# A change to a kernel

A Trainium2 kernel in raw Bass. Each change is traced through the code before it is run; then its result is given, and at the end why.

## The inputs

From the reference program:

~~~python
kernel_name = 'mk_prb_d1_jaxref_r4_2d4126'
~~~

The reference program's inputs, by name, type and shape:

~~~text
L0_attn_x: float32 [8, 512, 256]
L0_attn_W_q: float32 [256, 256]
L0_attn_b_q: float32 [256]
L0_attn_W_k: float32 [256, 256]
L0_attn_b_k: float32 [256]
L0_attn_W_v: float32 [256, 256]
L0_attn_b_v: float32 [256]
L0_attn_W_o: float32 [256, 256]
L0_attn_b_o: float32 [256]
L0_attn_rel_k_table: float32 [5, 16]
L0_attn_rel_v_table: float32 [5, 16]
L0_ffn_W_r: float32 [256, 256]
L0_ffn_W_k: float32 [256, 256]
L0_ffn_W_v: float32 [256, 256]
L0_ffn_mu_r: float32 [256]
L0_ffn_mu_k: float32 [256]
~~~

## The kernel

This version passes the check below. Parts that the changes do not touch are left out, as marked.

~~~python
from contextlib import ExitStack
import numpy as np
import concourse.bass as bass
from concourse import mybir
F32 = mybir.dt.float32
F16 = mybir.dt.float16
F32R = mybir.dt.float32r
I32 = mybir.dt.int32
ALU = mybir.AluOpType
ACT = mybir.ActivationFunctionType
P = 128
HEADS, HD = 16, 16
CH = 2
GROUP = 4
STEPS = 8
SLOTS = 8
LEAD = 3
SCALE = 0.25
M_UNIT = 64.0
TWO_UNITS = float(np.full(2, M_UNIT, np.float16).view(np.float32)[0])
MASKED = -1e30
HIGH_BITS = -4096
EPS = 1e-5
ROOT_GUESS = 0x5F3759DF
NEWTON = 3
KEY_AT = [768, 0, 512, 384]
HEAD_COLS = 1280
FILLS = [
# ... lines 29 to 34 left out
FILL_SLOT = {0: 0, 1: 1, 3: 2, 4: 3, 6: 4}
MAX_BANK = [n % 3 for n in range(STEPS * SLOTS - 1)] + [1]
JOBS = [
# ... lines 38 to 66 left out
BANK_OF = {(what, which): bank for what, which, _, _, bank, _ in JOBS}
class Batch:
    def __init__(self, offset, register=None):
        self.offset, self.register = offset, register
    def __add__(self, n):
        return Batch(self.offset + n, self.register)
    def __sub__(self, n):
        return self + -n
    @property
    def parity(self):
        return self.offset % 2
    def real(self, batches):
        return self.register is not None or 0 <= self.offset < batches
    def is_first(self, offset):
        return self.register is None and self.offset == offset
    def index(self):
        return self.offset if self.register is None else self.register * 2 + self.offset
class Count:
    def __init__(self, sem, n, first, unit=1):
        self.sem, self.n, self.first, self.unit = sem, n, first, unit
    def after(self, it, pos):
        fixed = (self.n * (it.offset - self.first[0]) + pos - self.first[1] + 1) * self.unit
        if it.register is None:
            return self.sem, max(fixed, 0)
        assert fixed > 0, "an event before the first, in the loop"
        return self.sem, it.register * (2 * self.n * self.unit) + fixed
    def happened(self, it, pos):
        return it.register is not None or (it.offset, pos) >= self.first
def rwkv_attention_block(nc, x, W_q, b_q, W_k, b_k, W_v, b_v, W_o, b_o, rel_k, rel_v, W_r, W_fk, W_fv,
                         mu_r, mu_k, out):
    BATCHES, SEQ, E = x.shape
    TB = SEQ // P
    NG = HEADS // GROUP
# ... lines 100 to 102 left out
    with ExitStack() as ctx:
        def sb(name, shape, dt=F32):
            return ctx.enter_context(nc.sbuf_tensor(name, shape, dt))
        def sem(name):
            return ctx.enter_context(nc.semaphore(name))
# ... lines 108 to 130 left out
        dx = sb("dx", [P, CH, SEQ])
        xr = sb("xr", [P, CH, SEQ])
        xk = dx
        x_high, x_low = (sb(n, [P, CH, SEQ], F32R) for n in ("x_high", "x_low"))
        cut = sb("cut", [P, SEQ])
# ... lines 136 to 169 left out
        split_q = [nc.dram_tensor(f"split_q{c}", (2 * P, SEQ), F16, kind="Internal").ap() for c in range(CH)]
        split_k = [nc.dram_tensor(f"split_k{c}", (2 * P, SEQ), F16, kind="Internal").ap() for c in range(CH)]
        bank = [ctx.enter_context(nc.psum_tensor(f"bank{i}", [P, 512], F32)) for i in range(8)]
        max_bank, fill_bank, o_bank, spare = bank[0:3], bank[3:5], bank[5], bank[6:8]
        weights_in = [sem(f"w_{n}_in") for n in ("q", "k", "v", "o", "ffn")]
        rows_in = sem("rows_in")
        consts_ready, vconsts_ready, turned_weights, cols_made = (
            sem(n) for n in ("consts_ready", "vconsts_ready", "turned_weights", "cols_made"))
        weights_taken, cols_taken, rows_ready, zeros_ready, w_halved = (
            sem(n) for n in ("weights_taken", "cols_taken", "rows_ready", "zeros_ready", "w_halved"))
        pool_waited, dve_waited, sp_waited = sem("pool_waited"), sem("dve_waited"), sem("sp_waited")
        def count(name, n, first, unit=1):
            return Count(sem(name), n, first, unit)
# ... lines 183 to 188 left out
        xf_stored = count("xf_stored", 2, (-1, 0))
# ... lines 190 to 196 left out
        split_stored = [count(f"split_stored{c}", 4, (-1, 0), 16) for c in range(CH)]
        stack_loaded = [count(f"stack_loaded{g}", 6, (0 if g == 3 else -1, 0), 16) for g in range(NG)]
        pairs_summed = count("pairs_summed", 1, (-1, 0))
        pairs_taken = count("pairs_taken", 1, (-1, 0))
# ... lines 201 to 207 left out
        x_halved = count("x_halved", 2, (-1, 0))
        x_high_made = count("x_high_made", 2, (-1, 0))
        xk_high_made = count("xk_high_made", 2, (-1, 0))
        x_rested = count("x_rested", 2, (-1, 0))
# ... lines 212 to 230 left out
        m_copied = count("m_copied", 4, (-1, 3))
        m_row = [count(f"m_row{g}", 1, (-1 if g == 0 else 0, 0), 16) for g in range(NG)]
        scored = count("scored", 40, (0, 0))
        probs_made = count("probs_made", 40, (0, 0))
        probs_masked = count("probs_masked", 32, (0, 0))
        o_added = count("o_added", 4, (0, 1))
        o_taken = count("o_taken", 4, (0, 2))
# ... lines 238 to 250 left out
        def spare_free(job, it):
            n, at, bank = job - 1, it, JOBS[job][4]
            while True:
                if n < 0:
                    n, at = n + len(JOBS), at - 1
                what, _, ahead, pos, b, _ = JOBS[n]
                if b == bank and (at.offset < -1 or (at + ahead).real(BATCHES)):
                    return last_read[what].after(at, pos)
                n -= 1
        def iterations(eng, body):
            for b in (-2, -1, 0):
                body(Batch(b))
            with eng.Fori(0, 3) as i:
                body(Batch(1, i))
                body(Batch(2, i))
            for b in (7, 8):
                body(Batch(b))
        def has_ln(it):
            return it.register is not None or it.offset <= 6
        def max_target(it, s):
            return (it, s + LEAD) if s + LEAD < STEPS else (it + 1, s + LEAD - STEPS)
        def max_back(n):
            back = 1
            while MAX_BANK[n - back] != MAX_BANK[n]:
                back += 1
            return back
        SETTLE = {1: (0, 1), 3: (0, 2), 5: (0, 3), 7: (1, 0)}
        TAIL = {0: (-1, 2), 2: (-1, 3), 4: (0, 0), 6: (0, 1)}
        TAKE = (5, 21, 38, 51)
        BAND = {1: (-1, 3), 3: (0, 0), 5: (0, 1), 7: (0, 2)}
# ... lines 281 to 283 left out
        def _(sp):
            def load_weights():
                for n, (src, dst) in enumerate(((W_q, w_whole[0]), (W_k, w_whole[1]), (W_v, w_v), (W_o, w_o))):
                    sp.dma_start(dst[:, :, :], src.rearrange("(c p) n -> p c n", p=P)).then_inc(weights_in[n], 16)
                for n, src in enumerate((W_r, W_fk, W_fv)):
                    sp.dma_start(probs[0][:, n, 0:CH * E].rearrange("p (c n) -> p c n", c=CH),
                                 src.rearrange("(c p) n -> p c n", p=P)).then_inc(weights_in[4], 16)
            def load_stack(it, g):
                c, half = g // 2, g % 2
# ... lines 293 to 306 left out
            def store_split(it, c):
                for n, (src, dst, half, ready) in enumerate((
                        (qh, split_q, 0, q_taken), (ql, split_q, 1, q_low),
                        (kh, split_k, 0, k_high), (kl, split_k, 1, k_low))):
                    if n == 0 and (it.register is not None or it.offset >= 0):
                        for g in (2 * c, 2 * c + 1):
                            sp.wait_ge(*stack_loaded[g].after(it if g == 3 else it - 1, 5))
                            sp.sem_inc(sp_waited, 1)
                    sp.wait_ge(*ready.after(it, c))
                    sp.dma_start(dst[c].rearrange("(h l e) t -> h l e t", l=2, e=HD)[:, half, :, :],
                                 src[:, c, :]).then_inc(split_stored[c].sem, 16)
            def body(it):
# ... lines 319 to 321 left out
                if has_ln(it):
# ... lines 323 to 327 left out
                    ahead = it + 2
                    where = ahead.offset if it.register is None else ahead.index() % BATCHES
                    sp.dma_start(x_nat[it.parity][:, :, :], x_rows[bass.ds(where, 1)].rearrange("o p t e -> p (o t) e")
                                 if it.register is not None else x_rows[where]).then_inc(x_loaded.sem, 16)
                if it.is_first(-2):
                    load_weights()
# ... lines 334 to 340 left out
                if late.real(BATCHES):
                    for j in range(2):
                        sp.wait_ge(*summed.after(it, j))
                        at = late.index()
                        dst = (out_rows[bass.ds(at, 1)].rearrange("o p t e -> p (o t) e")
                               if it.register is not None else out_rows[at])
                        sp.dma_start(dst[:, 2 * j:2 * j + 2, :], w_sum[late.parity][:, 2 * j:2 * j + 2, :]).then_inc(out_stored[j].sem, 16)
                if nxt.real(BATCHES):
                    sp.wait_ge(*v_taken.after(it, 1))
# ... lines 350 to 357 left out
            for j in range(2):
                sp.wait_ge(*out_stored[j].after(Batch(BATCHES), 0))
        @block.gpsimd
        def _(pool):
# ... lines 362 to 386 left out
            def split_q_low(it, c):
                pool.wait_ge(*q_taken.after(it, c))
                pool.wait_ge(*split_stored[c].after(it - 1, 3))
                nc.gpsimd.tensor_tensor(ql[:, c, :], qf[:, c, :], qh[:, c, :], ALU.subtract).then_inc(q_low.sem, 1)
            def split_k_low(it, c):
                pool.wait_ge(*k_high.after(it, c))
                pool.wait_ge(*split_stored[c].after(it - 1, 3))
                nc.gpsimd.tensor_tensor(kl[:, c, :], kf[:, c, :], kh[:, c, :], ALU.subtract).then_inc(k_low.sem, 1)
            def body(it):
                nxt = it + 1
                for s in range(STEPS):
                    if s == 0 and nxt.real(BATCHES):
                        for c in range(CH):
                            pool.wait_ge(*x_high_made.after(it, c))
                            nc.gpsimd.tensor_tensor(x_low[:, c, :], xf[:, c, 1:SEQ + 1], x_high[:, c, :].bitcast(F32),
                                                    ALU.subtract).then_inc(x_rested.sem, 1)
# ... lines 403 to 417 left out
                    if it.real(BATCHES):
                        g, i0 = s // 2, 2 * (s % 2)
                        pr = probs[g % 2][:, i0:i0 + 2, :]
                        for j, f in ((0, 2), (1, 3), (3, 3), (2, 4)):
                            pool.wait_ge(*probs_made.after(it, 5 * s + f))
                            pool.sem_inc(pool_waited, 1)
                            width = P if j == TB - 1 else P + 1
                            part = pr[:, :, KEY_AT[j]:KEY_AT[j] + width]
                            nc.gpsimd.affine_select(out=part, in_=part, compare_op=ALU.is_ge, fill=0.0, base=-2,
                                                    pattern=[[0, 2], [1, width]],
                                                    channel_multiplier=-1).then_inc(probs_masked.sem, 1)
                    if s == 1 and nxt.real(BATCHES):
                        split_q_low(it, 0)
# ... lines 431 to 440 left out
                    if s == 4 and nxt.real(BATCHES):
                        for c in range(CH):
                            pool.wait_ge(*xk_high_made.after(it, c))
                            nc.gpsimd.tensor_tensor(x_low[:, c, :], xk[:, c, :], x_high[:, c, :].bitcast(F32),
                                                    ALU.subtract).then_inc(xk_rested.sem, 1)
                    if s in BAND and (it + BAND[s][0]).real(BATCHES):
# ... lines 447 to 482 left out
        def _(act):
# ... lines 484 to 491 left out
            def take_weights():
                for n, dst in enumerate((w_rT, w_whole[2], w_fvT)):
                    act.wait_ge(turned_weights, n + 1)
                    nc.scalar.activation(dst[:, :, :], bank[3 + n][:, :].rearrange("p (c n) -> p c n", c=CH),
                                         ACT.Copy, scale=0.5 if dst is w_fvT else 1.0).then_inc(weights_taken, 1)
            def take_cols():
                act.wait_ge(cols_made, 1)
                nc.scalar.activation(cols[:, :, :], o_bank[:, 0:12].rearrange("p (a c) -> p a c", c=CH),
                                     ACT.Copy).then_inc(cols_taken, 1)
                act.wait_ge(cols_taken, 1)
            def take_gate(it, j):
                act.wait_ge(*gate_made.after(it, j))
                act.wait_ge(*ffn_added.after(it if j else it - 1, 1 - j))
                nc.scalar.activation(gate[:, 2 * j:2 * j + 2, :],
                                     spare[BANK_OF["gate", j]][:, :].rearrange("p (t n) -> p t n", t=2),
                                     ACT.Tanh, scale=0.5).then_inc(gate_taken.sem, 1)
            def body(it):
                nxt, late = it + 1, it - 1
                for s in range(STEPS):
                    for k in range(SLOTS):
                        n = SLOTS * s + k
                        if k == 0 and s in TAIL and (it + TAIL[s][0]).real(BATCHES):
                            at, g = it + TAIL[s][0], TAIL[s][1]
                            act.wait_ge(*o_added.after(at, g + 1))
                            act.wait_ge(*heads_turned.after(at, g + 1))
                            nc.scalar.activation(oT[:, :], o_bank[:, :], ACT.Copy).then_inc(o_taken.sem, 1)
                        if n == 5 and it.is_first(-1):
                            take_cols()
                        if n == 27 and it.is_first(-1):
                            take_weights()
                        if n in (1, 4) and nxt.real(BATCHES):
                            c = n // 4
                            act.wait_ge(*xn_turned.after(it, c))
                            act.wait_ge(*v_made.after(late, 1))
                            act.wait_ge(*mixed.after(late, 3))
                            nc.scalar.activation(xf[:, c, 1:SEQ + 1], spare[BANK_OF["xf", c]][:, :],
                                                 ACT.Copy).then_inc(xf_stored.sem, 1)
                        if n in (3, 7, 35, 37) and nxt.real(BATCHES):
                            c = (n % 32) // 5
                            halved, done = (x_halved, x_high_made) if n < 8 else (xk_halved, xk_high_made)
                            act.wait_ge(*halved.after(it, c))
                            act.wait_ge(*(ffn_k_made.after(late, 1) if n < 8 else k_made.after(it, 1)))
                            nc.scalar.activation(x_high[:, c, :], cut[:, :],
                                                 ACT.Copy).then_inc(done.sem, 1)
                        if s in SETTLE and n == {1: 12, 3: 26, 5: 42, 7: 59}[s] and (it + SETTLE[s][0]).real(BATCHES):
                            at, g = it + SETTLE[s][0], SETTLE[s][1]
                            act.wait_ge(*m_turned.after(at, g - 1))
                            before = (at, g - 1) if g else (at - 1, 3)
                            act.wait_ge(*m_row[before[1]].after(before[0] - (before[1] == 0), 0))
                            nc.scalar.activation(mT[:, :], spare[BANK_OF["m", g]][0:HEADS, 0:P // 2].bitcast(F16),
                                                 ACT.Copy).then_inc(m_copied.sem, 1)
                            act.wait_ge(*m_copied.after(at, g - 1))
                            act.dma_start(q_stack[g][64:65, :, :].rearrange("p h (t q) -> p (h t) q", q=P),
                                          mT[:, :]).then_inc(m_row[g].sem, 16)
                        if n in (12, 20) and nxt.real(BATCHES):
                            c = n // 20
                            src = spare[BANK_OF["q", c]]
                            act.wait_ge(*q_made.after(it, c))
                            act.wait_ge(*k_taken.after(late, c))
                            act.wait_ge(*split_stored[c].after(late, 3))
                            nc.scalar.activation(qf[:, c, :], src[:, :], ACT.Identity, bias=cols[:, 0, c:c + 1])
                            nc.scalar.activation(qh[:, c, :], src[:, :], ACT.Identity,
                                                 bias=cols[:, 0, c:c + 1]).then_inc(q_taken.sem, 1)
                        if n in (16, 24) and nxt.real(BATCHES):
                            c = n // 24
                            src = spare[BANK_OF["k", c]]
                            act.wait_ge(*k_made.after(it, c))
                            act.wait_ge(*k_taken.after(late, c))
                            act.wait_ge(*split_stored[c].after(late, 3))
                            nc.scalar.activation(kf[:, c, :], src[:, :], ACT.Identity, bias=cols[:, 1, c:c + 1])
# ... lines 562 to 600 left out
                                    if late.real(BATCHES):
                                        act.wait_ge(*o_made.after(it, 1))
                                nc.scalar.activation(xn[:, t, :], x_nat[it.parity][:, t, :], ACT.Identity,
                                                     bias=neg_mean[:, t:t + 1]).then_inc(centred.sem, 1)
                            if n > 44:
                                t = n - 45
                                act.wait_ge(*centred.after(it, t))
                                last = nc.scalar.activation(xn[:, t, :], xn[:, t, :], ACT.Copy, scale=rstd[:, t:t + 1])
                                if t == TB - 1:
                                    last.then_inc(xn_made.sem, 1)
                        if n == 57 and nxt.real(BATCHES):
                            take_gate(it, 0)
                        if k in FILL_SLOT and it.real(BATCHES):
                            f, g, i0 = FILL_SLOT[k], s // 2, 2 * (s % 2)
                            b, parts = (5 * s + f) % 2, FILLS[f]
                            act.wait_ge(*scored.after(it, 5 * s + f))
                            if f == 0 and s % 2 == 0:
                                act.wait_ge(*o_added.after(it, g - 1))
                            if f == 4:
                                dst = probs[g % 2][:, i0:i0 + 2, KEY_AT[2]:KEY_AT[2] + 256]
                                src = fill_bank[b][:, :].rearrange("p (h w) -> p h w", h=2)
                            else:
                                h, j, _ = parts[0]
                                dst = probs[g % 2][:, i0 + h, KEY_AT[j]:KEY_AT[j] + 512]
                                src = fill_bank[b][:, :]
                            nc.scalar.activation(dst, src, ACT.Exp, scale=SCALE).then_inc(probs_made.sem, 1)
                if nxt.real(BATCHES):
                    take_gate(it, 1)
            iterations(act, body)
        @block.vector
        def _(dve):
            def start_setup():
                dve.wait_ge(rows_in, 8 * 16)
                per_head = "p (h d) -> p h d"
                first_rel = rel_row[:, 0, :].unsqueeze(1).to_broadcast([1, HEADS, HD])
                nc.vector.tensor_tensor(rows[0:1, 1, :].rearrange(per_head, d=HD),
                                        b_k_row[:, :].rearrange(per_head, d=HD), first_rel, ALU.add)
                for n, r in ((2, 2), (3, 1)):
                    nc.vector.tensor_tensor(rows[0:1, n, :].rearrange(per_head, d=HD),
                                            rel_row[:, r, :].unsqueeze(1).to_broadcast([1, HEADS, HD]), first_rel,
                                            ALU.subtract)
                nc.vector.tensor_scalar(rows[0:1, 4:6, :], mu_rows[:, :, :], -1.0, 1.0, ALU.mult,
                                        ALU.add).then_inc(rows_ready, 1)
                for r in range(3):
                    wide = lambda n: rel_v_all[:, n, :].unsqueeze(1).to_broadcast([P, HEADS, HD])
                    first = wide(2) if r == 2 else b_v_all[:, :].rearrange(per_head, d=HD)
                    nc.vector.tensor_tensor(v_bias[:, r, :].rearrange(per_head, d=HD), first, wide(r % 2),
                                            ALU.subtract if r == 2 else ALU.add).then_inc(vconsts_ready, 1)
            def halve_weights(n):
                whole, high, low = w_whole[n], w_high[n], w_low[n]
                part = cut[:, :].rearrange("p (c n) -> p c n", c=CH)
                nc.vector.tensor_scalar(part.bitcast(I32), whole[:, :, :].bitcast(I32), HIGH_BITS, None,
                                        ALU.bitwise_and).then_inc(w_halved, 1)
                dve.wait_ge(w_halved, 3 * n + 1)
                nc.vector.tensor_copy(high[:, :, :], part).then_inc(w_halved, 1)
                dve.wait_ge(w_halved, 3 * n + 2)
                nc.vector.tensor_tensor(low[:, :, :], whole[:, :, :], high[:, :, :].bitcast(F32),
                                        ALU.subtract).then_inc(w_halved, 1)
            def halve_x(it, c, src, made, done):
                dve.wait_ge(*(x_high_made if made is xf_stored else xk_high_made).after(it, c - 1))
                if made is xf_stored:
                    dve.wait_ge(*xf_stored.after(it, c))
                else:
                    dve.wait_ge(*mixed.after(it, 2 + c))
                nc.vector.tensor_scalar(cut[:, :].bitcast(I32), src.bitcast(I32), HIGH_BITS, None,
                                        ALU.bitwise_and).then_inc(done.sem, 1)
            def finish_setup():
                dve.wait_ge(vconsts_ready, 3)
                dve.wait_ge(consts_ready, 15)
                dve.wait_ge(cols_taken, 1)
            def take_heads(it, s):
                at, g = it + TAIL[s][0], TAIL[s][1]
                src = spare[BANK_OF["heads", g]][:, :].rearrange("p (t h d) -> p t h d", t=TB, h=GROUP)
                dve.wait_ge(*heads_turned.after(at, g + 2))
                dve.wait_ge(*band_values.after(at, g + 1))
                dve.wait_ge(*y_made.after(at, g + 1))
                nc.vector.tensor_tensor(denom[:, :, :], src[:, :, :, HD],
                                        band_sum[:, :, :].rearrange("p h t -> p t h"),
                                        ALU.add).then_inc(head_step.sem, 1)
                nc.vector.tensor_tensor(num[:, :, :, :], src[:, :, :, 0:HD], band_v[:, :, :, :],
                                        ALU.add).then_inc(heads_taken.sem, 1)
            def invert(it, s):
                at, g = it + TAIL[s][0], TAIL[s][1]
                dve.wait_ge(*head_step.after(at, 2 * g + 4))
                nc.vector.reciprocal(inv[:, :, :], denom[:, :, :]).then_inc(head_step.sem, 1)
            def normalise(it, s):
                at, g = it + TAIL[s][0], TAIL[s][1]
                dve.wait_ge(*heads_taken.after(at, g + 2))
                dve.wait_ge(*head_step.after(at, 2 * g + 5))
                nc.vector.tensor_tensor(y[:, :, GROUP * g * HD:GROUP * (g + 1) * HD].rearrange("p t (h d) -> p t h d", d=HD),
                                        num[:, :, :, :], inv[:, :, :].unsqueeze(3).to_broadcast([P, TB, GROUP, HD]),
                                        ALU.mult).then_inc(y_made.sem, 1)
            def root_step_at(it, n):
                bits = mybir.dt.int32
                dve.wait_ge(*(root_step.after(it, n - 1) if n else ln_aggr.after(it, 0)))
                if n == 0:
                    nc.vector.tensor_scalar(neg_mean[:, :], mean_var[:, :, 0], -1.0, None, ALU.mult)
# ... lines 698 to 706 left out
                elif n % 3 == 1:
                    made = nc.vector.tensor_tensor(root_b[:, :], root_a[:, :], var_eps[:, :], ALU.mult)
                else:
                    made = nc.vector.scalar_tensor_tensor(rstd[:, :], root_b[:, :], 1.5, rstd[:, :], ALU.add, ALU.mult)
                made.then_inc(root_step.sem, 1)
# ... lines 712 to 714 left out
            def settle_max(it, s):
                at, g = it + SETTLE[s][0], SETTLE[s][1]
                apart = beside[:, :, GROUP * g:GROUP * (g + 1)].rearrange("p t h -> p h t")
                dve.wait_ge(*max_taken.after(at, 8 * (2 * g + 1 - LEAD) + 7))
                if g == 0:
                    dve.wait_ge(*beside_made.after(at - 1, 2))
                nc.vector.scalar_tensor_tensor(m16[g][:, :, :], mx[g][:, :, :], -1.0 / M_UNIT, apart,
                                               ALU.mult, ALU.min).then_inc(m_rounded.sem, 1)
            def prepare_band(it, n):
                scores = band[(it + 1).parity]
                if n == 0:
                    dve.wait_ge(*band_taken.after(it, 0))
                    made = nc.vector.memset(scores[0:1, 0, 1, :], MASKED)
                elif n == 1:
                    dve.wait_ge(*beside_made.after(it, 0))
                    made = nc.vector.tensor_tensor(beside[:, :, :], scores[:, :, 0, :], scores[:, :, 1, :], ALU.max)
                else:
                    dve.wait_ge(*beside_made.after(it, 1))
                    made = nc.vector.tensor_scalar(beside[:, :, :], beside[:, :, :], -1.0 / M_UNIT, None, ALU.mult)
                made.then_inc(beside_made.sem, 1)
            def shift_band(it, s):
                at, g = it + SETTLE[s][0], SETTLE[s][1]
                pair = band[at.parity][:, :, :, GROUP * g:GROUP * (g + 1)]
                dve.wait_ge(*m_rounded.after(at, g - 1))
                dve.wait_ge(*band_exped.after(at - 1, g - 1))
                for n in range(2):
                    last = nc.vector.scalar_tensor_tensor(band_arg[g][:, n], m16[g][:, :, :], M_UNIT,
                                                          pair[:, :, n, :].rearrange("p t h -> p h t"),
                                                          ALU.mult, ALU.add)
                last.then_inc(band_shifted.sem, 1)
            def body(it):
                nxt, late = it + 1, it - 1
                for s in range(STEPS):
                    for k in range(SLOTS):
                        n = SLOTS * s + k
                        if it.is_first(-1):
                            if n == 0:
                                start_setup()
                                for w in range(2):
                                    dve.wait_ge(weights_in[w], 16)
                                    halve_weights(w)
                            if n == 29:
                                dve.wait_ge(weights_taken, 2)
                                halve_weights(2)
                            if n == 10:
                                finish_setup()
                        for part, lag in ((take_heads, 0), (invert, 1), (normalise, 2)):
                            begun = (n - lag) // SLOTS
                            if n - lag in TAKE and (it + TAIL[begun][0]).real(BATCHES):
                                part(it, begun)
                        if s in SETTLE and k < 2 and (it + SETTLE[s][0]).real(BATCHES):
                            (settle_max, shift_band)[k](it, s)
                        if n in (9, 62) and (it + n // 62).real(BATCHES):
                            at, j, pos = (it, 1, 0) if n == 9 else (nxt, 0, 1)
                            dve.wait_ge(*ffn_v_made.after(it, pos))
                            dve.wait_ge(*gate_taken.after(at - 1, j))
                            half = gate[:, 2 * j:2 * j + 2, :]
                            nc.vector.scalar_tensor_tensor(half, half, 1.0,
                                                           spare[BANK_OF["ffn_v", j]][:, :].rearrange("p (t n) -> p t n", t=2),
                                                           ALU.add, ALU.mult).then_inc(ffn_v_taken.sem, 1)
                        if n in (18, 19, 26, 27) and nxt.real(BATCHES):
                            c, part = (n - 18) // 8, (n - 18) % 8
                            if part == 0:
                                dve.wait_ge(*k_high.after(it, c))
                                dve.wait_ge(*q_taken.after(it, c))
                                dve.wait_ge(*pairs_summed.after(late, 0))
                                dve.wait_ge(*v_shifted.after(late, 2))
                                nc.vector.scalar_tensor_tensor(band_prod[:, 0, c, :], kf[:, c, :], cols[:, 2, c:c + 1],
                                                               qf[:, c, :], ALU.add, ALU.mult)
                            else:
                                nc.vector.scalar_tensor_tensor(band_prod[:, 1, c, 1:SEQ], kf[:, c, 0:SEQ - 1],
                                                               cols[:, 3, c:c + 1], qf[:, c, 1:SEQ],
                                                               ALU.add, ALU.mult).then_inc(k_taken.sem, 1)
                        if n in (2, 6) and nxt.real(BATCHES):
                            c = n // 6
                            halve_x(it, c, xf[:, c, 1:SEQ + 1], xf_stored, x_halved)
                        if n in (34, 35) and nxt.real(BATCHES):
                            c = n - 34
                            halve_x(it, c, xk[:, c, :], None, xk_halved)
                        if n in (13, 15, 20, 24) and nxt.real(BATCHES):
                            c = (13, 15, 20, 24).index(n) % 2
                            dst, row = (xr, 4) if n < 20 else (xk, 5)
                            dve.wait_ge(*dx_made.after(it, c))
                            if n >= 20:
                                dve.wait_ge(*mixed.after(it, c))
                            nc.vector.scalar_tensor_tensor(dst[:, c, :], dx[:, c, :], cols[:, row, c:c + 1],
                                                           xf[:, c, 1:SEQ + 1], ALU.mult,
                                                           ALU.add).then_inc(mixed.sem, 1)
                        if n in (31, 32, 46, 47) and nxt.real(BATCHES):
                            j, r = (n - 31) // 15, (n - 31) % 15
                            src = spare[BANK_OF["v", j]][:, :].rearrange("p (t h d) -> p t h d", t=2, h=HEADS)
                            if r == 0:
                                dve.wait_ge(*v_made.after(it, j))
                            if n == 31:
                                dve.wait_ge(*pairs_summed.after(it, 0))
                            ts = slice(2 * j, 2 * j + 2)
                            dst = (v0[nxt.parity][:, ts, :, 0:HD],
                                   v_next[:, ts, :].rearrange("p t (h d) -> p t h d", d=HD))[r]
                            bias = v_bias[:, r, :].rearrange("p (h d) -> p h d", d=HD).unsqueeze(1)
                            last = nc.vector.tensor_tensor(dst, src, bias.to_broadcast([P, 2, HEADS, HD]), ALU.add)
                            if r == 1:
                                last.then_inc(v_taken.sem, 1)
                        if n in (40, 44) and late.real(BATCHES):
                            j = (n - 40) // 4
                            dve.wait_ge(*o_made.after(it, j))
                            dve.wait_ge(*ffn_added.after(late, 0))
                            w = w_sum[late.parity][:, 2 * j:2 * j + 2, :]
                            nc.vector.tensor_tensor(w, w,
                                                    spare[BANK_OF["o", j]][:, :].rearrange("p (t n) -> p t n", t=2),
                                                    ALU.add).then_inc(summed.sem, 1)
                        if n in (49, 55) and nxt.real(BATCHES):
                            c = (n - 49) // 6
                            dve.wait_ge(*relu_made.after(it, c))
                            nc.vector.scalar_tensor_tensor(ffn_act[:, c, :], spare[BANK_OF["ffn_k", c]][:, :], 0.0,
                                                           ffn_act[:, c, :], ALU.max, ALU.mult).then_inc(ffn_k_taken.sem, 1)
                        if n in (10, 11, 12, 14) and has_ln(it):
                            t = (10, 11, 12, 14).index(n)
                            if t == 0:
                                dve.wait_ge(*x_loaded.after(it, 0))
# ... lines 834 to 860 left out
        def _(pe):
            def turn_weights():
                pe.wait_ge(weights_in[4], 3 * 16)
                pe.wait_ge(cols_taken, 1)
                for n in range(3):
                    for ci in range(CH):
                        for di in range(CH):
                            at = E * di + P * ci
                            last = nc.tensor.transpose(bank[3 + n][:, E * ci + P * di:E * ci + P * (di + 1)],
                                                       probs[0][:, n, at:at + P], ident[:, :])
                    last.then_inc(turned_weights, 1)
            def turn_rows():
                pe.wait_ge(rows_ready, 1)
                for r in range(6):
                    for c in range(CH):
                        last = nc.tensor.matmul(o_bank[:, CH * r + c:CH * r + c + 1], rows[0:1, r, P * c:P * (c + 1)],
                                                one[:, :], start=True, stop=True)
                last.then_inc(cols_made, 1)
            def wait_for_setup(n):
# ... lines 880 to 887 left out
                if n == 26:
                    turn_weights()
                    pe.wait_ge(weights_in[2], 16)
                    pe.wait_ge(weights_in[3], 16)
                if n == 40:
                    pe.wait_ge(zeros_ready, 2 * NG)
# ... lines 894 to 897 left out
            def spare_work(it, job, n):
                what, which, ahead, pos, b, parts = JOBS[job]
                of, late, dst = it + ahead, it - 1, spare[b]
                token_blocks = dict(v=(w_v, xf, 1, v_made), o=(w_o, yT, 0, o_made), gate=(w_rT, xr, 0, gate_made),
                                    ffn_v=(w_fvT, ffn_act, 0, ffn_v_made))
                channel_blocks = dict(q=(0, q_made), k=(1, k_made), ffn_k=(2, ffn_k_made))
                if n == 0:
                    pe.wait_ge(*spare_free(job, it))
                if what in token_blocks:
                    if n == 0:
                        if what == "o":
                            pe.wait_ge(*yT_stored.after(it, 1))
                        if what == "ffn_v":
                            pe.wait_ge(*ffn_k_taken.after(it if which == 0 else late, 1))
                        if what == "gate":
                            pe.wait_ge(*mixed.after(it, 1))
# ... lines 914 to 917 left out
                    at = first + P * (2 * which + t)
                    last = nc.tensor.matmul(dst[:, E * t:E * (t + 1)], src[:, ci, at:at + P], weights[:, ci, :],
                                            start=(ci == 0), stop=(ci == CH - 1))
                    if n == 3:
                        last.then_inc(done.sem, 1)
                elif what in channel_blocks:
                    if n == 0:
                        pe.wait_ge(*(xk_rested if what == "ffn_k" else x_rested).after(it, 1))
                    w, done = channel_blocks[what]
                    ci, pair = n // 3, n % 3
                    weights = (w_high, w_high, w_low)[pair][w]
                    src = (x_high, x_low, x_high)[pair]
                    last = nc.tensor.matmul(dst[:, :], weights[:, ci, P * which:P * (which + 1)],
                                            src[:, ci, :], start=(n == 0), stop=(n == 3 * CH - 1))
                    if n == 3 * CH - 1:
                        last.then_inc(done.sem, 1)
                elif what == "heads":
                    pe.wait_ge(*o_taken.after(of, which + 2))
                    for t in range(TB):
                        last = nc.tensor.transpose(dst[:, P * t:P * (t + 1)], oT[:, P * t:P * (t + 1)], ident[:, :])
                    last.then_inc(heads_turned.sem, 1)
                elif what == "m":
                    pe.wait_ge(*m_rounded.after(of, which - 1))
                    nc.tensor.transpose(dst[0:HEADS, 0:P // 2].bitcast(F16),
                                        m16[which][:, :, :].rearrange("p h t -> p (h t)"),
                                        ident16[:, :]).then_inc(m_turned.sem, 1)
                elif what == "xf":
                    pe.wait_ge(*xn_made.after(late, 0))
                    for t in range(TB):
                        last = nc.tensor.transpose(dst[:, P * t:P * (t + 1)], xn[:, t, P * which:P * (which + 1)], ident[:, :])
                    last.then_inc(xn_turned.sem, 1)
                elif what == "yT":
                    pe.wait_ge(*y_made.after(late, 5))
                    for t in range(TB):
                        last = nc.tensor.transpose(dst[:, P * t:P * (t + 1)], y[:, t, P * which:P * (which + 1)], ident[:, :])
                    last.then_inc(y_turned.sem, 1)
                elif what == "pairs":
                    pe.wait_ge(*k_taken.after(it, 1))
                    for a in range(2):
                        for c in range(CH):
                            at = 32 * (2 * a + c)
                            last = nc.tensor.matmul(dst[at:at + 32, :], head_ones[:, :], band_prod[:, a, c, :],
                                                    start=True, stop=True, skip_group_check=True)
                    last.then_inc(pairs_summed.sem, 1)
                elif what == "band":
                    pe.wait_ge(*pairs_taken.after(it, 0))
                    for t in range(TB):
                        last = nc.tensor.transpose(dst[:, P * t:P * (t + 1)], pair_rows[:, P * t:P * (t + 1)], ident[:, :])
                    last.then_inc(band_turned.sem, 1)
            def body(it):
                for s in range(STEPS):
                    for k in range(SLOTS):
                        if it.is_first(-1):
                            wait_for_setup(8 * s + k)
                        at, pair = max_target(it, s)
                        if at.real(BATCHES):
                            g, i, qb = pair // 2, 2 * (pair % 2) + k // 4, TB - 1 - k % 4
                            if pair % 2 == 0 and k == 0:
                                pe.wait_ge(*stack_loaded[g].after(at if g == 3 else at - 1, 5))
                            pe.wait_ge(*max_taken.after(it, 8 * s + k - max_back(8 * s + k)))
                            nc.tensor.matmul(max_bank[MAX_BANK[8 * s + k]][:, 0:P * (qb + 1)], q_stack[g][:, i, P * qb:P * (qb + 1)],
                                             k_stack[g][:, i, 0:P * (qb + 1)], start=True,
                                             stop=True).then_inc(max_scored.sem, 1)
                        if k in FILL_SLOT and it.real(BATCHES):
                            f, g, i0 = FILL_SLOT[k], s // 2, 2 * (s % 2)
                            b, parts = (5 * s + f) % 2, FILLS[f]
                            if f == 0 and s % 2 == 0:
                                pe.wait_ge(*m_row[g].after(it - 1 if g == 0 else it, 0))
                            pe.wait_ge(*probs_made.after(it, 5 * s + f - 2))
                            for h, j, col in parts:
                                last = nc.tensor.matmul(fill_bank[b][:, col:col + SEQ - P * j],
                                                        k_stack[g][:, i0 + h, P * j:P * (j + 1)],
                                                        q_stack[g][:, i0 + h, P * j:SEQ], start=True, stop=True)
                            last.then_inc(scored.sem, 1)
                        at = it if s >= 2 else it - 1
                        if k in (2, 5) and at.real(BATCHES):
                            g = (s - 2) // 2 % NG
                            j = 2 * (s % 2) + (k - 2) // 3
                            if j == 0:
                                pe.wait_ge(*probs_masked.after(at, 8 * g + 7))
                                pe.wait_ge(*o_taken.after(at, g + 1))
                                if g == 0:
                                    pe.wait_ge(*v_taken.after(at - 1, 1))
                            for i in range(GROUP):
                                last = nc.tensor.matmul(o_bank[32 * i:32 * (i + 1), P * j:SEQ],
                                                        v0[at.parity][:, j, GROUP * g + i, :],
                                                        probs[g % 2][:, i, KEY_AT[j]:KEY_AT[j] + SEQ - P * j],
                                                        start=(j == 0), stop=(j == TB - 1), skip_group_check=True)
                            if j == TB - 1:
                                last.then_inc(o_added.sem, 1)
                        for job, (_, _, ahead, _, _, slots) in enumerate(JOBS):
                            if (it + ahead).real(BATCHES):
                                for part, slot in enumerate(slots):
                                    if slot == 8 * s + k:
                                        spare_work(it, job, part)
            iterations(pe, body)
_INS = ["L0_attn_x", "L0_attn_W_q", "L0_attn_b_q", "L0_attn_W_k", "L0_attn_b_k", "L0_attn_W_v", "L0_attn_b_v",
        "L0_attn_W_o", "L0_attn_b_o", "L0_attn_rel_k_table", "L0_attn_rel_v_table", "L0_ffn_W_r", "L0_ffn_W_k",
        "L0_ffn_W_v", "L0_ffn_mu_r", "L0_ffn_mu_k"]
def kernel(**inputs):
    import numpy as _np
    import concourse.bacc as _bacc
    from concourse import mybir as _mybir
    from concourse.bass_utils import run_bass_kernel_spmd as _run
    nc = _bacc.Bacc("TRN2", target_bir_lowering=False, num_devices=1, dynamic_dma_scratch_size=4096)
    arrays, args = {}, []
    for name in _INS:
        a = _np.ascontiguousarray(inputs[name])
        arrays[f"in_{name}_dram"] = a
        args.append(nc.dram_tensor(f"in_{name}_dram", a.shape, _mybir.dt.from_np(a.dtype), kind="ExternalInput").ap())
    shape = inputs["L0_attn_x"].shape
    args.append(nc.dram_tensor("out_0_dram", shape, _mybir.dt.float32, kind="ExternalOutput").ap())
# ... lines 1030 to 1033 left out
~~~

## The check

Each version is built for the chip and then run in the instruction-level simulator with its race detector on. The run must end, and the outputs must be finite and agree with the reference within bounds. A version can fail by a data race, a semaphore race, a deadlock, NaN or inf, wrong values, a read of memory that it has not written, or a refusal by the build. The simulator fills memory that was never written with NaN and refuses most reads of bytes that still belong to an earlier tile.

## Change 1, to the kernel above

~~~diff
--- before.py
+++ after.py
@@ -526,8 +526,8 @@
                             act.wait_ge(*mixed.after(late, 3))
                             nc.scalar.activation(xf[:, c, 1:SEQ + 1], spare[BANK_OF["xf", c]][:, :],
                                                  ACT.Copy).then_inc(xf_stored.sem, 1)
-                        if n in (3, 7, 35, 37) and nxt.real(BATCHES):
-                            c = (n % 32) // 5
+                        if n in (3, 6, 35, 37) and nxt.real(BATCHES):
+                            c = int(n in (6, 37))
                             halved, done = (x_halved, x_high_made) if n < 8 else (xk_halved, xk_high_made)
                             act.wait_ge(*halved.after(it, c))
                             act.wait_ge(*(ffn_k_made.after(late, 1) if n < 8 else k_made.after(it, 1)))
@@ -629,7 +629,7 @@
             iterations(act, body)
         @block.vector
         def _(dve):
-            def start_setup():
+            def make_rows():
                 dve.wait_ge(rows_in, 8 * 16)
                 per_head = "p (h d) -> p h d"
                 first_rel = rel_row[:, 0, :].unsqueeze(1).to_broadcast([1, HEADS, HD])
@@ -641,6 +641,8 @@
                                             ALU.subtract)
                 nc.vector.tensor_scalar(rows[0:1, 4:6, :], mu_rows[:, :, :], -1.0, 1.0, ALU.mult,
                                         ALU.add).then_inc(rows_ready, 1)
+            def add_value_biases():
+                per_head = "p (h d) -> p h d"
                 for r in range(3):
                     wide = lambda n: rel_v_all[:, n, :].unsqueeze(1).to_broadcast([P, HEADS, HD])
                     first = wide(2) if r == 2 else b_v_all[:, :].rearrange(per_head, d=HD)
@@ -648,6 +650,8 @@
                                             ALU.subtract if r == 2 else ALU.add).then_inc(vconsts_ready, 1)
             def halve_weights(n):
                 whole, high, low = w_whole[n], w_high[n], w_low[n]
+                if n > 0:
+                    dve.wait_ge(*x_high_made.after(Batch(-1), n - 1))
                 part = cut[:, :].rearrange("p (c n) -> p c n", c=CH)
                 nc.vector.tensor_scalar(part.bitcast(I32), whole[:, :, :].bitcast(I32), HIGH_BITS, None,
                                         ALU.bitwise_and).then_inc(w_halved, 1)
@@ -749,10 +753,14 @@
                         n = SLOTS * s + k
                         if it.is_first(-1):
                             if n == 0:
-                                start_setup()
-                                for w in range(2):
-                                    dve.wait_ge(weights_in[w], 16)
-                                    halve_weights(w)
+                                dve.wait_ge(weights_in[0], 16)
+                                halve_weights(0)
+                                make_rows()
+                            if n == 4:
+                                dve.wait_ge(weights_in[1], 16)
+                                halve_weights(1)
+                            if n == 9:
+                                add_value_biases()
                             if n == 29:
                                 dve.wait_ge(weights_taken, 2)
                                 halve_weights(2)
@@ -785,17 +793,17 @@
                                 nc.vector.scalar_tensor_tensor(band_prod[:, 1, c, 1:SEQ], kf[:, c, 0:SEQ - 1],
                                                                cols[:, 3, c:c + 1], qf[:, c, 1:SEQ],
                                                                ALU.add, ALU.mult).then_inc(k_taken.sem, 1)
-                        if n in (2, 6) and nxt.real(BATCHES):
-                            c = n // 6
+                        if n in (2, 5) and nxt.real(BATCHES):
+                            c = n // 5
                             halve_x(it, c, xf[:, c, 1:SEQ + 1], xf_stored, x_halved)
                         if n in (34, 35) and nxt.real(BATCHES):
                             c = n - 34
                             halve_x(it, c, xk[:, c, :], None, xk_halved)
-                        if n in (13, 15, 20, 24) and nxt.real(BATCHES):
-                            c = (13, 15, 20, 24).index(n) % 2
-                            dst, row = (xr, 4) if n < 20 else (xk, 5)
+                        if n in (13, 15, 28, 30) and nxt.real(BATCHES):
+                            c = (13, 15, 28, 30).index(n) % 2
+                            dst, row = (xr, 4) if n < 28 else (xk, 5)
                             dve.wait_ge(*dx_made.after(it, c))
-                            if n >= 20:
+                            if n >= 28:
                                 dve.wait_ge(*mixed.after(it, c))
                             nc.vector.scalar_tensor_tensor(dst[:, c, :], dx[:, c, :], cols[:, row, c:c + 1],
                                                            xf[:, c, 1:SEQ + 1], ALU.mult,
@@ -993,8 +1001,9 @@
                         if k in (2, 5) and at.real(BATCHES):
                             g = (s - 2) // 2 % NG
                             j = 2 * (s % 2) + (k - 2) // 3
+                            if j < TB - 1:
+                                pe.wait_ge(*probs_masked.after(at, 8 * g + (4, 5, 7)[j]))
                             if j == 0:
-                                pe.wait_ge(*probs_masked.after(at, 8 * g + 7))
                                 pe.wait_ge(*o_taken.after(at, g + 1))
                                 if g == 0:
                                     pe.wait_ge(*v_taken.after(at - 1, 1))
~~~

### Trace

1. Hunks in order.
 - ACT: x_high slots go from n = 3, 7 to 3, 6, with `c = int(n in (6, 37))`; touches `cut`, `x_high`, `x_high_made`, `xk_high_made`.
 - DVE: `start_setup` is split into `make_rows` (`rows`, `rows_ready`) and `add_value_biases` (`v_bias`, `vconsts_ready`).
 - DVE: `halve_weights(n > 0)` gains a wait on `x_high_made`; touches `cut`, `w_halved`.
 - DVE: setup is spread over n = 0, 4, 9, 29.
 - DVE: the second x halving moves from n = 6 to 5; xk mixing moves from 20, 24 to 28, 30 (`mixed`, `dx`/`xk`).
 - PE: the single `probs_masked` wait at 8g+7 becomes waits at 8g+4, 8g+5, 8g+7 for j = 0, 1, 2.

2. ACT index. n = 3 gives c 0, 6 gives 1, 35 gives 0, 37 gives 1. The old formula gave 0, 1, 0, 1 for 3, 7, 35, 37. `halved` and `done` still select on n < 8. The order of increments of `x_high_made` is unchanged.

3. `cut` during it = -1, by hand. `x_high_made` has n = 2, first (-1, 0), so `after(Batch(-1), 0)` is 1 and position 1 is 2.
 - DVE n=0: `halve_weights(0)` writes `cut`, and waits w_halved 1 before the copy and 2 before the subtract. The copy out of `cut` is therefore complete.
 - DVE n=2: `halve_x` c=0 waits x_high_made 0 and xf_stored 1, then overwrites `cut`; x_halved becomes 1.
 - ACT n=3 reads `cut`; x_high_made becomes 1.
 - DVE n=4: does `halve_weights(1)` overwrite what ACT is reading? `dve.wait_ge(*x_high_made.after(Batch(-1), n - 1))` asks for 1, so that read is done. It then waits w_halved 4 and 5.
 - DVE n=5: `halve_x` c=1 waits x_high_made 1 and xf_stored 2. The weight copy out of `cut` was finished at w_halved 5.
 - ACT n=6 reads; x_high_made becomes 2.
 - DVE n=29: `halve_weights(2)` asks for 2, then w_halved 7 and 8.
 - DVE n=34: `halve_x` for xk writes after w_halved 8.
 Every reader of `cut` is waited for before its next writer.

4. Can these waits close a circle? DVE n=2 needs ACT n=1; ACT n=3 needs DVE n=2; DVE n=4 needs ACT n=3; DVE n=5 needs ACT n=4; ACT n=6 needs DVE n=5. ACT n=5, `take_cols`, needs PE's `cols_made`, which needs `rows_ready`, and `make_rows` now runs at DVE n=0, before any wait on ACT. ACT n=1 and n=4 need PE's xf transposes. The slots in JOBS and part of `wait_for_setup` are left out. A PE wait there for w_halved 6 ahead of the first xf transpose would be circular, since DVE n=4 now follows ACT n=3; no printed line shows such a wait.

5. Do the q and k matmuls still see finished weights? PE waits `x_rested.after(it, 1)`, which Pool increments after x_high_made 2, which ACT increments after x_halved 2, made at DVE n=5. Weight set 1 is issued at n=4, before that, and the Trainium skill's PSUM page states that the VectorE queue is strict FIFO. The printed chain therefore keeps both weight sets ahead of the matmuls. For ffn_k the same chain runs through xk: n=29 precedes n=34 and 35.

6. The split setup. `add_value_biases` carries no wait of its own. Its inputs `b_v_all` and `rel_v_all` were covered by `dve.wait_ge(rows_in, 8 * 16)`, which is now in `make_rows` at n=0 on the same queue, earlier than n=9. `per_head` is defined again in the new function. `finish_setup` at n=10 waits vconsts_ready 3, after the n=9 increments, so it cannot starve. `v_bias` is first used in the printed lines by DVE at n=31.

7. Steady trip, it = 1 of the loop. DVE n=5 runs `take_heads` first, then `halve_x`; before, it ran `take_heads`, `invert`, `halve_x`. So `halve_x` waits on less of DVE's own work. ACT n=6 now takes x_high before its Exp f=4 (k=6) rather than after. Does PE need that Exp in order to deliver what DVE n=5 waits for? Fill f at PE waits for `5 * s + f - 2`: slot 6 needs f=2 (ACT n=3), slot 8 needs f=3 (ACT n=4), and slot 9 is the first to need f=4. So PE runs through slot 8 without it. ACT's own xf at n=4 already precedes Exp f=3, which slot 8 needs, so the xf transpose must lie at slot 7 or earlier in the passing order too. The max chain agrees: slot 7 needs max_taken 4 (back 3), and DVE has dealt with n up to 4 before n=5 if its reductions go slot by slot; those lines are left out. The heads transpose for n=5 waits o_taken from ACT n=0, and its slot is left out. No circle appears.
 Across iterations, `cut` was last read by ACT n=37; xf_stored comes from a later ACT instruction in a strict FIFO queue, so `halve_x` at n=2 is ordered after that read.

8. xk mixing. Indices 13, 15, 28, 30 give c = 0, 1, 0, 1, and the positions of `mixed` stay 0, 1 (xr), 2, 3 (xk). `xk = dx` is written in place: n=28 and n=30 wait `mixed.after(it, c)`, so xr's read of `dx` is done. Readers: `halve_x` at 34, 35 waits `mixed.after(it, 2 + c)`, still later than 30; Pool reads `xk` at s=4 after xk_high_made from ACT 35, 37, which follows those halvings. `xf`, read by DVE until n=30, is overwritten by ACT next trip only after `mixed.after(late, 3)`. At it=-1 the halving at n=29 sits between the two mixes; it waits weights_taken 2 from ACT n=27, whose PE source at n=26 waits for no xk result in the printed lines. Some of Pool's lines are left out.

9. PE's probs waits. Pool masks each s in the order j = 0, 1, 3, 2, one increment each. For group g, s=2g gives positions 8g+0..3 and s=2g+1 gives 8g+4 (j=0), 8g+5 (j=1), 8g+6 (j=3), 8g+7 (j=2). The matmul j reads all four heads, thus both values of s.
 - j=0 needs 8g+4: given. j=1 needs 8g+5: given. j=2 needs 8g+7: given. j=3 needs 8g+6 and has no wait, but the j=2 wait at 8g+7 stands earlier on PE.
 For g=0 the waited counts are 5, 6, 8; for g=3 they are 29, 30, 32.

10. Are neighbouring writes disjoint from the early reads? The j=0 matmul reads columns 768:1280; the later masks write 0:129, 384:512 and 512:641; Exp f=4 writes 512:768. j=1 reads 0:384, and the mask of j=3 begins at 384. Do the masks imply that the unmasked tails are written? Each mask's `probs_made` wait already had to cover both heads' Exp over that j, and one Exp writes 512 columns at once; the f=3 wait for j=1 covers all earlier Exps. Reuse of `probs[g % 2]` is still guarded by `o_added.after(it, g - 1)`, made at j=3. Could a Pool count arrive out of order? The Trainium skill's GPSIMD page says that Pool instructions need not separate the cores, but that an instruction completes only when all eight are done; each core takes the instructions in order, so count 8g+5 implies the earlier mask.

11. Weighing. The riskiest new access is the overwrite of `cut` by `halve_weights(1)` between two x halvings, closed by `dve.wait_ge(*x_high_made.after(Batch(-1), n - 1))`. The early probs reads are closed by the indices (4, 5, 7). What remains is a possible deadlock through the unseen part of `wait_for_setup` or the JOBS slots. The forecast is a pass.

Verdict before the run: it passes the check (chance of passing: 87 in 100).

### Result

The version passed the check.

## Why change 1 passed

A near version failed with a data race:

~~~text
RaceCondition: Single-core race (core 0)
WRITE(cut) without proper synchronization with prior op WRITE(cut) which is DVE instruction #29, but this WRITE is only synchronized with DVE instructions through #23.
Prior Instruction I-2504 : DVE TensorScalarPtr wait:S[xf_stored]>=1 out=[dt.int32@cut_set:[[512, 128], [1, 512]]] in=[dt.int32@xf_set+1:[[1026, 128], [1, 512]], -4096] op0=AluOpType.bitwise_and reverse0=False op1=AluOpType.bypass reverse1=False apply_transpose=False is_tensor_scalar_addr=False is_scalar_tensor_tensor=False is_tensor_tensor_scan=False negate_second_output=False  update:S[x_halved]++1
[cut]
~~~

From that version to this one:

~~~diff
--- before.py
+++ after.py
@@ -651,4 +651,6 @@
             def halve_weights(n):
                 whole, high, low = w_whole[n], w_high[n], w_low[n]
+                if n > 0:
+                    dve.wait_ge(*x_high_made.after(Batch(-1), n - 1))
                 part = cut[:, :].rearrange("p (c n) -> p c n", c=CH)
                 nc.vector.tensor_scalar(part.bitcast(I32), whole[:, :, :].bitcast(I32), HIGH_BITS, None,
~~~

The weakest place is the scratch buffer `cut`. The kernel before ran `halve_weights(0)` and `halve_weights(1)` at n == 0, ahead of every `halve_x`; only `halve_weights(2)` came later, at n == 29. Now `halve_weights(1)` runs at n == 4, between the `halve_x` calls of n = 2 and n = 5, while ACT reads `cut` at n = 3.

The line that keeps it right is `dve.wait_ge(*x_high_made.after(Batch(-1), n - 1))`. For n = 1 it asks for 1, which ACT posts after reading `cut`, itself after `x_halved`. For n = 2 it asks for 2.

The near version lacks only that guard. Its message names the prior write: wait `S[xf_stored]>=1`, source `xf_set+1`, update `S[x_halved]`, which is `halve_x` with c = 0. The later write is not named; likely it is the `bitwise_and` of `halve_weights(1)`, since `halve_x` with c = 1 waits for `x_high_made` 1.

The deciding rule comes from the message: the checker asks for a synchronised order between two DVE writes of `cut`, and queue position alone did not supply it. From the code, the missing wait also leaves ACT's read unordered against the overwrite; that pair is not in the message, and its effect on a chip is not run.

The trace in hindsight. The forecast was right. Step 3 decided it: it traced `cut` through n = 0, 2, 4 and 5 and closed the overwrite with the added wait. It argued mainly from ACT's read; the same wait orders the two writes that the near version's message is about.



Step 4 rested on unseen PE waits in `wait_for_setup` and the JOBS slots, and step 7 on unseen DVE reductions and JOBS slots; the pass settles both deadlock doubts for the simulator. Step 10 relied on the contents of FILLS, left out, without saying so. Step 5 leaned on queue order for weight set 1; whether an unseen PE wait also covers it is not printed.

To carry over. When setup work that shares a scratch buffer is moved between the main loop's uses of it, check that each new write waits on a semaphore that follows the previous write and the other engine's read, even when both writes are on one queue.
